# Attention phase: software-pipeline stage lags moved by one step, and the order of score and key matmuls within a TensorE step

A Trainium2 kernel in raw Bass, reviewed for correctness before it was run.

## The reference

~~~python
import numpy as np
import jax
import jax.numpy as jnp
def _softmax(x, axis=-1):
    return jax.nn.softmax(x, axis=axis)
def _gelu(x):
    return jax.nn.gelu(x, approximate=True)
def _silu(x):
    return jax.nn.silu(x)
def _sigmoid(x):
    return jax.nn.sigmoid(x)
def _layernorm(x, axis=-1, eps=1e-05):
    m = jnp.mean(x, axis=axis, keepdims=True)
    v = jnp.var(x, axis=axis, keepdims=True)
    return (x - m) / jnp.sqrt(v + eps)
def _scatter_add(tgt, idx, src, axis=0):
    return tgt.at[idx].add(src)
def _segment_sum(src, seg, n):
    return jax.ops.segment_sum(src, seg, n)
kernel_name = 'mk_flamingo_gated_d1_seqx_r2_308a24'
def setup_inputs(seed: int=0):
    np.random.seed(seed)
    _w = jnp.asarray
    def _rec_inputs():
        import jax
        import jax.numpy as jnp
        _rk = jax.random.key(seed)
        x = 7.22e-05 + 1 * jax.random.normal(jax.random.fold_in(_rk, 1), (4, 1024, 512), jnp.float32)
        _lenS = 1024 - jax.random.randint(jax.random.fold_in(_rk, 7), (4,), 0, max(1, 1024 // 4) + 1, jnp.int32)
        _lenS2 = 2048 - jax.random.randint(jax.random.fold_in(_rk, 8), (4,), 0, max(1, 2048 // 4) + 1, jnp.int32)
        _ctx_768P = jax.random.normal(jax.random.fold_in(_rk, 11), (4, 16, 384), jnp.float32)
        _ctx_768c = jax.random.dirichlet(jax.random.fold_in(_rk, 511), 0.3 * jnp.ones((16,), jnp.float32), (4, 2048))
        _ctx_768t = jnp.einsum('bsk,bkd->bsd', _ctx_768c, _ctx_768P)
        _ctx_768t = _ctx_768t * jax.lax.rsqrt(jnp.mean(jnp.square(_ctx_768t)) + 1e-12) * 0.953939
        ctx_768 = -0.000191848 + 0.999787 * (_ctx_768t + 0.3 * jax.random.normal(jax.random.fold_in(_rk, 611), (4, 2048, 384), jnp.float32))
        _g = jax.random.normal(jax.random.fold_in(_rk, 9001), (2, 1), jnp.float32)
        _g = jnp.sign(_g) * jnp.maximum(jnp.abs(_g), 1.0) + (_g == 0) * 1.0
        g_xattn = _g[0]
        g_ffn = _g[1]
        return (x, ctx_768, g_xattn, g_ffn)
    x, ctx_768, g_xattn, g_ffn = _rec_inputs()
    def _L0_xattn_setup():
        import jax, jax.numpy as jnp
        import numpy as np
        NUM_HEADS = 16
        CLAMP = 10000.0
        key = jax.random.key(seed)
        ks = jax.random.split(key, 8)
        B, Nq, Nkv, Cq, Ckv = (4, 1024, 1024, 512, 384)
        s_q = 1.0 / np.sqrt(Cq)
        s_kv = 1.0 / np.sqrt(Ckv)
        return {'query': jax.random.normal(ks[0], (B, Nq, Cq), jnp.float32), 'key_value': jax.random.normal(ks[1], (B, Nkv, Ckv), jnp.float32), 'Wq': jax.random.normal(ks[2], (Cq, Cq), jnp.float32) * s_q, 'bq': jnp.zeros((Cq,), jnp.float32), 'Wk': jax.random.normal(ks[3], (Ckv, Cq), jnp.float32) * s_kv, 'bk': jnp.zeros((Cq,), jnp.float32), 'Wv': jax.random.normal(ks[4], (Ckv, Cq), jnp.float32) * s_kv, 'bv': jnp.zeros((Cq,), jnp.float32), 'Wo': jax.random.normal(ks[5], (Cq, Cq), jnp.float32) * s_q, 'bo': jnp.zeros((Cq,), jnp.float32)}
    _L0_xattn_all = _L0_xattn_setup()
    _L0_xattn_in = {k: v for k, v in _L0_xattn_all.items() if k in ('Wq', 'bq', 'Wk', 'bk', 'Wv', 'bv', 'Wo', 'bo')}
    del _L0_xattn_all
    def _L0_ffn_setup():
        import jax, jax.numpy as jnp
        import numpy as np
        B, S, H, F, G = (8, 1024, 512, 2048, 128)
        EPS = 1e-05
        def _dequant(q, scales, g):
            K, N = q.shape
            w = (q.astype(jnp.float32) - 128.0).reshape(K // g, g, N) * scales[:, None, :]
            return w.reshape(K, N)
        key = jax.random.key(seed)
        ks = jax.random.split(key, 8)
        x = jax.random.normal(ks[0], (B, S, H), dtype=jnp.float32)
        ln_gamma = jnp.ones((H,), jnp.float32)
        ln_beta = jnp.zeros((H,), jnp.float32)
        fc1_q = jax.random.randint(ks[1], (H, F), 0, 128, dtype=jnp.int32)
        fc2_q = jax.random.randint(ks[2], (F, H), 0, 128, dtype=jnp.int32)
        fc1_scales = jax.random.uniform(ks[3], (H // G, F), jnp.float32) * 0.02 + 0.001
        fc2_scales = jax.random.uniform(ks[4], (F // G, H), jnp.float32) * 0.02 + 0.001
        fc1_bias = jax.random.normal(ks[5], (F,), jnp.float32) * 0.02
        fc2_bias = jax.random.normal(ks[6], (H,), jnp.float32) * 0.02
        return {'x': x, 'ln_gamma': ln_gamma, 'ln_beta': ln_beta, 'fc1_q': fc1_q, 'fc1_scales': fc1_scales, 'fc1_bias': fc1_bias, 'fc2_q': fc2_q, 'fc2_scales': fc2_scales, 'fc2_bias': fc2_bias}
    _L0_ffn_all = _L0_ffn_setup()
    _L0_ffn_in = {k: v for k, v in _L0_ffn_all.items() if k in ('ln_gamma', 'ln_beta', 'fc1_q', 'fc1_scales', 'fc1_bias', 'fc2_q', 'fc2_scales', 'fc2_bias')}
    del _L0_ffn_all
    return {'x': x, 'ctx_768': ctx_768, 'g_xattn': g_xattn, 'g_ffn': g_ffn, 'L0_xattn_Wq': _L0_xattn_in['Wq'], 'L0_xattn_bq': _L0_xattn_in['bq'], 'L0_xattn_Wk': _L0_xattn_in['Wk'], 'L0_xattn_bk': _L0_xattn_in['bk'], 'L0_xattn_Wv': _L0_xattn_in['Wv'], 'L0_xattn_bv': _L0_xattn_in['bv'], 'L0_xattn_Wo': _L0_xattn_in['Wo'], 'L0_xattn_bo': _L0_xattn_in['bo'], 'L0_ffn_ln_gamma': _L0_ffn_in['ln_gamma'], 'L0_ffn_ln_beta': _L0_ffn_in['ln_beta'], 'L0_ffn_fc1_q': _L0_ffn_in['fc1_q'], 'L0_ffn_fc1_scales': _L0_ffn_in['fc1_scales'], 'L0_ffn_fc1_bias': _L0_ffn_in['fc1_bias'], 'L0_ffn_fc2_q': _L0_ffn_in['fc2_q'], 'L0_ffn_fc2_scales': _L0_ffn_in['fc2_scales'], 'L0_ffn_fc2_bias': _L0_ffn_in['fc2_bias']}
def reference(x, ctx_768, g_xattn, g_ffn, L0_xattn_Wq, L0_xattn_bq, L0_xattn_Wk, L0_xattn_bk, L0_xattn_Wv, L0_xattn_bv, L0_xattn_Wo, L0_xattn_bo, L0_ffn_ln_gamma, L0_ffn_ln_beta, L0_ffn_fc1_q, L0_ffn_fc1_scales, L0_ffn_fc1_bias, L0_ffn_fc2_q, L0_ffn_fc2_scales, L0_ffn_fc2_bias):
    import jax
    import jax.numpy as jnp
    def _L0_xattn_ref(query, key_value, Wq, bq, Wk, bk, Wv, bv, Wo, bo):
        import jax, jax.numpy as jnp
        import numpy as np
        NUM_HEADS = 16
        CLAMP = 10000.0
        B, Nq, Cq = query.shape
        Nkv = key_value.shape[1]
        H = NUM_HEADS
        D = Cq // H
        scale = D ** (-0.5)
        q = (query @ Wq + bq).reshape(B, Nq, H, D).transpose(0, 2, 1, 3)
        k = (key_value @ Wk + bk).reshape(B, Nkv, H, D).transpose(0, 2, 1, 3)
        v = (key_value @ Wv + bv).reshape(B, Nkv, H, D).transpose(0, 2, 1, 3)
        attn = jnp.einsum('bhqd,bhkd->bhqk', q, k) * scale
        attn = jnp.clip(attn, -CLAMP, CLAMP)
        attn = jax.nn.softmax(attn, axis=-1)
        attn = jnp.where(jnp.any(jnp.isnan(attn)), jnp.asarray(1.0 / Nkv, attn.dtype), attn)
        x = jnp.einsum('bhqk,bhkd->bqhd', attn, v).reshape(B, Nq, Cq)
        return x @ Wo + bo
    def _L0_ffn_ref(x, ln_gamma, ln_beta, fc1_q, fc1_scales, fc1_bias, fc2_q, fc2_scales, fc2_bias):
        import jax, jax.numpy as jnp
        import numpy as np
        B, S, H, F, G = (8, 1024, 512, 2048, 128)
        EPS = 1e-05
        def _dequant(q, scales, g):
            K, N = q.shape
            w = (q.astype(jnp.float32) - 128.0).reshape(K // g, g, N) * scales[:, None, :]
            return w.reshape(K, N)
        residual = x
        mu = jnp.mean(x, axis=-1, keepdims=True)
        var = jnp.mean(jnp.square(x - mu), axis=-1, keepdims=True)
        h = (x - mu) * jax.lax.rsqrt(var + EPS) * ln_gamma + ln_beta
        hf = h.reshape(-1, H)
        w1 = _dequant(fc1_q, fc1_scales, G)
        y = hf @ w1 + fc1_bias
        y = jax.nn.silu(y)
        w2 = _dequant(fc2_q, fc2_scales, G)
        z = y @ w2 + fc2_bias
        return residual + 0.5 * z.reshape(residual.shape)
    x = x + jnp.tanh(g_xattn[0]) * _L0_xattn_ref(_layernorm(x, axis=-1), ctx_768, L0_xattn_Wq, L0_xattn_bq, L0_xattn_Wk, L0_xattn_bk, L0_xattn_Wv, L0_xattn_bv, L0_xattn_Wo, L0_xattn_bo)
    x = x + jnp.tanh(g_ffn[0]) * _L0_ffn_ref(_layernorm(x, axis=-1), L0_ffn_ln_gamma, L0_ffn_ln_beta, L0_ffn_fc1_q, L0_ffn_fc1_scales, L0_ffn_fc1_bias, L0_ffn_fc2_q, L0_ffn_fc2_scales, L0_ffn_fc2_bias)
    return x
_drawn_inputs = setup_inputs
def setup_inputs(seed=0):
    import zlib
    import numpy as np
    out = dict(_drawn_inputs(seed))
    spreads = {'L0_xattn_bq': (0.0, 0.8),
     'L0_xattn_bk': (0.0, 0.8),
     'L0_xattn_bv': (0.0, 0.457),
     'L0_xattn_bo': (0.0, 0.603),
     'L0_ffn_ln_gamma': (1.0, 0.2),
     'L0_ffn_ln_beta': (0.0, 0.1)}
    factors = {'L0_ffn_fc1_bias': 8.0, 'L0_ffn_fc2_bias': 8.0}
    for name, (base, spread) in spreads.items():
        noise = np.random.default_rng([zlib.crc32(name.encode()), seed]).standard_normal(out[name].shape)
        drawn = base * np.exp(spread * noise) if base else spread * noise
        out[name] = jnp.asarray(drawn.astype(out[name].dtype))
    for name, factor in factors.items():
        out[name] = (out[name] * factor).astype(out[name].dtype)
    return out
~~~

## The kernel before

This version passed the check below.

Parts that the change does not touch are left out, as marked.

~~~python
from contextlib import ExitStack
import concourse.bass as bass
from concourse import mybir
ALU = mybir.AluOpType
ACT = mybir.ActivationFunctionType
AX_X = mybir.AxisListType.X
F32 = mybir.dt.float32
F32R = mybir.dt.float32r
I32 = mybir.dt.int32
P = 128
BANK = 512
HEADS = 16
D = 32
CLAMP = 10000.0
EPS = 1e-5
ZERO_POINT = 128.0
W1_EARLY = 4
def need(eng, sem, value):
    if isinstance(value, int) and value <= 0:
        return
    eng.wait_ge(sem, value)
def wait_alone(eng, sem, value, passed):
# ... lines 23 to 39 left out
class Core:
    def __init__(self, nc, ctx):
        self.nc, self.ctx = nc, ctx
        self.ps = ctx.enter_context(nc.psum_tensor("ps", [P, 8, BANK], F32))
    def sb(self, ctx, name, shape, dt=F32):
        return ctx.enter_context(self.nc.sbuf_tensor(name, shape, dt))
    def sem(self, ctx, name):
        return ctx.enter_context(self.nc.semaphore(name))
# ... lines 48 to 55 left out
def project_queries(k, A, x, wq, bq, qT_d):
    nc, ps = k.nc, k.ps
    B, SQ, C = x.shape
    KT = C // P
    CH = B * SQ // BANK
    PER = SQ // BANK
    TT = BANK // P
    SCALE = float(D) ** -0.5
# ... lines 64 to 242 left out
def project_keys_values(k, A, ctx_in, wk, bk, wv, bv, kT_d, v_d):
    nc, ps = k.nc, k.ps
    B, SK, CK = ctx_in.shape
    C = wk.shape[1]
    KT, MT = CK // P, C // P
    CH = B * SK // BANK
    PER = SK // BANK
    TT = BANK // P
    OUT = MT + TT
# ... lines 252 to 344 left out
                        for n, (a, b, kt) in enumerate(parts):
                            mm = pe.matmul(ps[:, 4 + m, :], a[0][:, kt, P * m:P * (m + 1)], b[par][:, kt, :],
                                           start=(n == 0), stop=(n == len(parts) - 1))
                        mm.then_inc(kv_done, 1)
                    for t in range(TT):
                        need(pe, klo_done, MT * c + t + 1)
                        parts = [(a, b, kt) for kt in range(KT)
                                 for a, b in ((cT_hi, w_hi), (cT_hi, w_lo), (cT_lo, w_hi))]
                        for n, (a, b, kt) in enumerate(parts):
                            mm = pe.matmul(ps[:, 4 + t, :], a[par][:, kt, P * t:P * (t + 1)], b[1][:, kt, :],
                                           start=(n == 0), stop=(n == len(parts) - 1))
                        mm.then_inc(kv_done, 1)
            run_steps(pe, step, CH, 2, first=2, tail=1)
            pe.wait_ge(path, 5)
            for i in range(3):
                mm = pe.transpose(ps[0:1, 0, P * i:P * (i + 1)], ends[:, i:i + 1], A["ident"][:, :])
            mm.then_inc(path_pe, 1)
            pe.wait_ge(path, 10)
            pe.matmul(ps[:, 1, 0:1], one_row[:, :], pick[:, 2:3], start=True, stop=True).then_inc(path_pe, 1)
        @block.scalar
        def _(act):
            def step(base, slot):
                if (s := at(base, slot, 0, 2, CH)) is not None:
                    need(act, kv_done, OUT * (s - 1))
                    for kt in range(KT):
                        need(act, c_turned, KT * s + kt + 1)
                        act.activation(cT_hi[slot][:, kt, :], ps[:, kt, :], ACT.Identity).then_inc(chi_done, 1)
                if (c := at(base, slot, 1, 2, CH)) is not None:
                    par = (slot - 1) % 2
                    need(act, stored[par], 48 * (base + (slot - 1) // 2))
                    need(act, bound_done, 2 * MT * (c - 1))
                    if isinstance(c, int) and c == 0:
                        act.wait_ge(w_in, 64)
                    for m in range(MT):
                        need(act, kv_done, OUT * c + m + 1)
                        act.activation(k_hi[par][:, m, :], ps[:, 4 + m, :], ACT.Identity, bias=k_bias[:, m:m + 1]) \
                            .then_inc(khi_done, 1)
            run_steps(act, step, CH, 2, first=2, tail=1)
        @block.vector
        def _(dve):
            def prepare_weights():
                dve.wait_ge(w_in, 64)
                for i in range(2):
                    dve.tensor_copy(w_hi[i][:, :, :], w[i][:, :, :]).then_inc(setup, 1)
                for i in range(2):
                    dve.wait_ge(setup, i + 1)
                    dve.tensor_tensor(w_lo[i][:, :, :], w[i][:, :, :], w_hi[i][:, :, :].bitcast(F32),
                                      ALU.subtract).then_inc(setup, 1)
            def step(base, slot):
                if (s := at(base, slot, 0, 2, CH)) is not None:
                    need(dve, kv_done, OUT * (s - 1))
                    for kt in range(KT):
                        need(dve, chi_done, KT * s + kt + 1)
                        dve.tensor_tensor(cT_lo[slot][:, kt, :], ps[:, kt, :], cT_hi[slot][:, kt, :].bitcast(F32),
                                          ALU.subtract).then_inc(clo_done, 1)
                    if isinstance(s, int) and s == 0:
                        prepare_weights()
                if (c := at(base, slot, 1, 2, CH)) is not None:
                    par = (slot - 1) % 2
                    need(dve, stored[par], 48 * (base + (slot - 1) // 2))
                    for m in range(MT):
                        dve.wait_ge(khi_done, MT * c + m + 1)
                        hi = k_hi[par][:, m, :].bitcast(F32)
                        dve.scalar_tensor_tensor(k_lo[par][:, m, :], ps[:, 4 + m, :], k_bias[:, m:m + 1], hi,
                                                 ALU.add, ALU.subtract).then_inc(klo_done, 1)
                        need(dve, finite_done, MT * c + m)
                        dve.scalar_tensor_tensor(A["not_finite"][:, :], hi, 0.0, A["not_finite"][:, :], ALU.mult,
                                                 ALU.add).then_inc(finite_done, 1)
                    for t in range(TT):
                        dve.wait_ge(kv_done, OUT * c + MT + t + 1)
                        dve.tensor_tensor(v_out[par][:, :, D * t:D * (t + 1)],
                                          ps[:, 4 + t, :].rearrange("p (h d) -> p h d", d=D),
                                          v_bias[:, :].rearrange("p (h d) -> p h d", d=D), ALU.add) \
                            .then_inc(v_done, 1)
            run_steps(dve, step, CH, 2, first=2, tail=1)
            dve.wait_ge(finite_done, MT * CH)
            dve.wait_ge(bound_done, 2 * MT * CH)
            dve.tensor_reduce(ends[:, 0:1], A["q_sq_sum"][:, :], AX_X, ALU.max).then_inc(path, 1)
            dve.tensor_reduce(ends[:, 1:2], A["k_sq_sum"][:, :], AX_X, ALU.max).then_inc(path, 1)
            dve.tensor_reduce(ends[:, 3:4], A["not_finite"][:, :], AX_X, ALU.add).then_inc(path, 1)
            dve.memset(one_row[:, :], 1.0).then_inc(path, 1)
            dve.wait_ge(path, 4)
            dve.tensor_tensor(ends[:, 2:3], ends[:, 3:4], ends[:, 3:4], ALU.not_equal).then_inc(path, 1)
            dve.wait_ge(path_pe, 1)
            dve.tensor_reduce(found[:, 0:3], ps[0:1, 0, 0:3 * P].rearrange("p (i n) -> p i n", n=P), AX_X,
                              ALU.max).then_inc(path, 1)
            dve.wait_ge(path, 6)
            dve.tensor_tensor(pick[:, 0:1], found[:, 0:1], found[:, 1:2], ALU.mult).then_inc(path, 1)
            dve.wait_ge(path, 7)
            dve.tensor_scalar(pick[:, 1:2], pick[:, 0:1], (0.99 * CLAMP / D) ** 2, None, ALU.is_gt).then_inc(path, 1)
            dve.tensor_scalar(pick[:, 2:3], found[:, 2:3], -CLAMP, CLAMP, ALU.mult, ALU.add).then_inc(path, 1)
            dve.wait_ge(path, 9)
            dve.tensor_tensor(A["clip_path"][:, :], pick[:, 1:2], found[:, 2:3], ALU.max).then_inc(path, 1)
            dve.wait_ge(path_pe, 2)
            dve.tensor_copy(A["clip_high"][:, :], ps[:, 1, 0:1]).then_inc(path, 1)
            dve.wait_ge(path, 11)
            dve.tensor_scalar(A["clip_low"][:, :], A["clip_high"][:, :], -1.0, None, ALU.mult).then_inc(path, 1)
def attend(k, A, shape, qT_d, kT_d, v_d, oT_d, sum_d, inv_d, w1_raw, fc1_q, fc1_scales, w1_loaded):
    nc, ps = k.nc, k.ps
    B, SQ, SK = shape
    N_HEADS = B * HEADS
    HALVES = SQ // BANK
    QT = BANK // P
    PER_HEAD = HALVES * QT
    BUFS = 3
    UNROLL = BUFS * PER_HEAD
    BODY = UNROLL // QT
    STEPS = N_HEADS * PER_HEAD
    UNITS = N_HEADS * HALVES
    KVT = SK // P
    TURN, KEYS, PV, SUMS, FOLD = 6, 7, (10, 11), 12, 13
    TAIL = FOLD + 1 - QT
    RING = 3
    SPLITS = 6
    GP_ADDS = 5
    PARTS = 3 * D
    assert SK == 4 * BANK and HALVES == 2 and KVT == 16
    assert BODY * KVT % RING == 0
    def key_bank(lane, kv):
        return 4 + (KVT * lane + kv) % RING
    def unit_at(base, slot, lag):
        if at(base, slot, lag, UNROLL, STEPS) is None:
            return None, None, None
        return BODY * base + (slot - lag) // QT, (slot - lag) // QT % BODY, (slot - lag) % QT
    with ExitStack() as ctx:
        sb = lambda name, shape, dt=F32: k.sb(ctx, "at_" + name, shape, dt)
        sem = lambda name: k.sem(ctx, "at_" + name)
        k_stack = [sb(f"k_stack{i}", [P, SK], F32R) for i in range(BUFS)]
        q_stack = [sb(f"q_stack{i}", [P, SQ], F32R) for i in range(BUFS)]
        v_head = [sb(f"v_head{i}", [P, KVT, D]) for i in range(BUFS)]
        probT = [sb(f"probT{i}", [P, KVT, BANK]) for i in range(2)]
        gp_sum = [sb(f"gp_sum{i}", [P, 2, BANK]) for i in range(2)]
        half_max = sb("half_max", [P, BODY * QT, 2])
        row_max = sb("row_max", [P, QT])
        neg_pair = sb("neg_pair", [P, QT, 2])
        neg_lo = sb("neg_lo", [P, QT, 1])
        neg = sb("neg", [P, D], F32R)
        turned = [sb(f"turned{i}", [P, D]) for i in range(HALVES)]
        partial = sb("partial", [P, BANK])
        result = [sb(f"result{i}", [P, BANK]) for i in range(2)]
        ident_r = sb("ident_r", [P, P], F32R)
        ones = sb("ones", [P, D])
        ones_wide = sb("ones_wide", [P, BANK])
        clipped = sb("clipped", [P, 2 * BANK])
        wide = sb("wide", [P, 2, QT, P], F32R)
        neg_rows = [sb(f"neg_rows{i}", [P, BANK]) for i in range(2)]
        shifted = [sb(f"shifted{i}", [P, BANK]) for i in range(2)]
        const = sem("const")
        qk_loaded = [sem(f"qk_loaded{i}") for i in range(BUFS)]
        v_loaded = [sem(f"v_loaded{i}") for i in range(BUFS)]
        score_done = sem("score_done")
        max_done = sem("max_done")
        split_done = sem("split_done")
        row_loaded = sem("row_loaded")
        row_turned = sem("row_turned")
        row_copied = sem("row_copied")
        tile_done = sem("tile_done")
        clip_done = sem("clip_done")
        shift_done = sem("shift_done")
        exp_done = sem("exp_done")
        gp_added = sem("gp_added")
        pv_done = sem("pv_done")
        partial_done = sem("partial_done")
        partial_read = sem("partial_read")
        fold_done = sem("fold_done")
        gather_done = sem("gather_done")
        stored = [sem(f"stored{i}") for i in range(2)]
        sums_in = sem("sums_in")
        inverted = sem("inverted")
        block = ctx.enter_context(nc.Block())
        EARLY = N_HEADS - HEADS
        early_sums = [t[0:EARLY * HALVES, :] for t in (clipped[:, 0:BANK], clipped[:, BANK:2 * BANK], ones_wide)]
        def by_path(eng, steps):
            clipping = eng.value_load(A["clip_path"][0:1, 0:1], min_val=0, max_val=1)
            with eng.If(clipping > 0):
                steps(eng, True)
            with eng.Else():
                steps(eng, False)
        @block.gpsimd
        def _(pool):
            def step(base, lane):
                unit = BODY * base + lane
                if isinstance(unit, int) and unit >= UNITS:
                    return
                pairs = probT[lane % 2]
                need(pool, fold_done, unit - 1)
                pool.wait_ge(exp_done, KVT * unit + 4)
                pool.tensor_tensor(gp_sum[lane % 2][:, :, :], pairs[:, 0:2, :], pairs[:, 2:4, :], ALU.add) \
                    .then_inc(gp_added, 1)
                for i in range(1, GP_ADDS):
                    pool.wait_ge(exp_done, KVT * unit + 2 * i + 4)
                    pool.wait_ge(gp_added, GP_ADDS * unit + i)
                    pool.tensor_tensor(gp_sum[lane % 2][:, :, :], gp_sum[lane % 2][:, :, :],
                                       pairs[:, 2 * i + 2:2 * i + 4, :], ALU.add).then_inc(gp_added, 1)
            pool.memset(ones[:, :], 1.0).then_inc(const, 1)
            pool.memset(ones_wide[:, :], 1.0).then_inc(const, 1)
            run_steps(pool, step, UNITS, BODY, first=1)
        @block.sync
        def _(sp):
            def lay_out_maxima(head, slot, half):
                unit = HALVES * head + half
                sp.wait_ge(split_done, SPLITS * (unit + 1))
                rows = q_stack[slot][PARTS:PARTS + 2, BANK * half:BANK * (half + 1)].bitcast(F32) \
                    .rearrange("w (t g r) -> w t g r", t=QT, g=P // D)
                for g in range(P // D):
                    block = turned[half][D * g:D * g + 2 * QT, :]
                    sp.dma_start(rows[:, :, g, :], block).then_inc(row_loaded, 16)
            def step(base, slot):
                if (n := at(base, slot, 0, BUFS, N_HEADS)) is not None:
                    need(sp, tile_done, HALVES * KVT * (n - BUFS + 1))
                    r = bass.ds(D * n, D)
                    for g in range(3):
                        rows = slice(D * g, D * (g + 1))
                        sp.dma_start(q_stack[slot][rows, :].bitcast(F32), qT_d[g // 2][r, :]) \
                            .then_inc(qk_loaded[slot], 16)
                        sp.dma_start(k_stack[slot][rows, :].bitcast(F32), kT_d[g % 2][r, :]) \
                            .then_inc(qk_loaded[slot], 16)
                    need(sp, pv_done, HALVES * (n - BUFS + 1))
                    sp.dma_start(v_head[slot][:, :, :].rearrange("p t d -> p (t d)"),
                                 v_d[bass.ds(n, 1)].rearrange("h p n -> (h p) n")).then_inc(v_loaded[slot], 16)
                if (n := at(base, slot, 2, BUFS, N_HEADS)) is not None:
# ... lines 566 to 568 left out
                    for half in range(HALVES):
                        if last and half == 0:
                            load_early_sums()
                        if last and half == 1:
                            sp.wait_ge(inverted, 3)
                            sp.dma_start(inv_d[0:EARLY, :].rearrange("h (a n) -> (h a) n", n=BANK), early_sums[0]) \
                                .then_inc(sums_in, 16)
                        sp.wait_ge(gather_done, HALVES * n + half + 1)
                        cols = slice(BANK * half, BANK * (half + 1))
                        sp.dma_start(oT_d[bass.ds(D * n, D), cols], result[half][0:D, :]).then_inc(stored[half], 16)
                        for i in range(3):
                            sp.dma_start(sum_d[i][bass.ds(n, 1), cols], result[half][D * (i + 1):D * (i + 1) + 1, :]) \
                                .then_inc(stored[half], 16)
                if (n := at(base, slot, 1, BUFS, N_HEADS)) is not None:
                    lay_out_maxima(n, (slot - 1) % BUFS, 0)
            def load_early_sums():
                for half in range(HALVES):
                    sp.wait_ge(stored[half], 64 * EARLY)
                sp.wait_ge(const, 4 + 2 * BUFS)
                sp.wait_ge(max_done, 2 * STEPS)
                for i in range(3):
                    sp.dma_start(early_sums[i], sum_d[i][0:EARLY, :].rearrange("h (a n) -> (h a) n", n=BANK)) \
                        .then_inc(sums_in, 16)
            run_steps(sp, step, N_HEADS, BUFS, first=2, tail=BUFS)
            sp.wait_ge(row_loaded, 64 * UNITS)
            for half in range(HALVES):
                sp.wait_ge(stored[half], 64 * N_HEADS)
            sp.wait_ge(sums_in, 64)
        def pe_steps(pe, clipping):
            def scores(base, slot, n):
                s = at(base, slot, 0, UNROLL, STEPS)
                if s is None:
                    return
                buf = slot // PER_HEAD
                rows = slice(P * (slot % PER_HEAD), P * (slot % PER_HEAD + 1))
                if n == 0 and slot % PER_HEAD == 0:
                    pe.wait_ge(qk_loaded[buf], 96 * base + 96)
                if n % 2 == 0:
                    need(pe, max_done, 2 * (s - 1) + n // 2 + 1)
                mm = pe.matmul(ps[:, n, :], q_stack[buf][0:PARTS, rows],
                               k_stack[buf][0:PARTS, BANK * n:BANK * (n + 1)], start=True, stop=True)
                if n % 2:
                    mm.then_inc(score_done, 1)
            def keys(base, slot, i):
                unit, lane, r = unit_at(base, slot, KEYS)
                if unit is None:
                    return
                kv = 4 * r + i
                buf, rows = lane // HALVES, PARTS if clipping else PARTS + 2
                if kv == 0:
                    pe.wait_ge(row_loaded, 64 * (unit + 1))
                    if clipping:
                        pe.wait_ge(row_copied, unit + 1)
                need(pe, exp_done, KVT * unit + kv - RING + 1)
                q = BANK * (lane % HALVES)
                pe.matmul(ps[:, key_bank(lane, kv), :],
                          k_stack[buf][0:rows, P * kv:P * (kv + 1)], q_stack[buf][0:rows, q:q + BANK],
                          start=True, stop=True).then_inc(tile_done, 1)
            def spread_maxima(base, slot):
                unit, lane, r = unit_at(base, slot, TURN)
                if unit is None or r or not clipping:
                    return
                pe.wait_ge(split_done, SPLITS * (unit + 1))
                need(pe, gather_done, unit - 1)
                for t in range(QT):
                    cols = slice(P * t, P * (t + 1))
                    for part in range(2):
                        mm = pe.matmul(ps[:, 7, cols], wide[:, part, t, :], ident_r[:, :],
                                       start=(part == 0), stop=(part == 1))
                mm.then_inc(row_turned, 1)
            def values(base, slot, lag, rounds):
                unit, lane, r = unit_at(base, slot, lag)
                if unit is None or r:
                    return
                buf = lane // HALVES
                pe.wait_ge(exp_done, KVT * unit + 4 * rounds[-1] + 4)
                if rounds[0] == 0:
                    n_loads = (BODY * base + (slot - lag) // QT) // HALVES // BUFS if isinstance(base, int) else \
                        base + (slot - lag) // UNROLL
                    pe.wait_ge(v_loaded[buf], 16 * n_loads + 16)
                    need(pe, gather_done, unit)
                    if clipping and not (isinstance(unit, int) and unit + 1 >= UNITS):
                        pe.wait_ge(row_copied, unit + 2)
                for r in rounds:
                    for g in range(4):
                        mm = pe.matmul(ps[D * g:D * (g + 1), 7, :], v_head[buf][:, 4 * r + g, :],
                                       probT[lane % 2][:, 4 * r + g, :], start=(r == 0), stop=(r == QT - 1))
                if rounds[-1] == QT - 1:
                    mm.then_inc(pv_done, 1)
            def fold_values(base, slot):
                unit, lane, r = unit_at(base, slot, SUMS)
                if unit is None or r:
                    return
                pe.wait_ge(partial_done, unit + 1)
                pe.matmul(ps[0:D, 7, :], A["fold"][:, :], partial[:, :], start=True, stop=True)
                for g in range(1, 4):
                    mm = pe.matmul(ps[D * g:D * (g + 1), 7, :], ones[:, :], probT[lane % 2][:, KVT - 5 + g, :],
                                   start=True, stop=False)
                mm.then_inc(partial_read, 1)
            def last_sums(base, slot):
                unit, lane, r = unit_at(base, slot, FOLD)
                if unit is None or r:
                    return
                pe.wait_ge(gp_added, GP_ADDS * (unit + 1))
                for g, tile in ((1, probT[lane % 2][:, KVT - 1, :]), (2, gp_sum[lane % 2][:, 0, :]),
                                (3, gp_sum[lane % 2][:, 1, :])):
                    mm = pe.matmul(ps[D * g:D * (g + 1), 7, :], ones[:, :], tile, start=False, stop=True)
                mm.then_inc(fold_done, 1)
            def step(base, slot):
                scores(base, slot, 0)
                keys(base, slot, 0)
                scores(base, slot, 1)
                keys(base, slot, 1)
                spread_maxima(base, slot)
                values(base, slot, PV[0], (0, 1))
                values(base, slot, PV[1], (2, 3))
                fold_values(base, slot)
                last_sums(base, slot)
                scores(base, slot, 2)
                keys(base, slot, 2)
                scores(base, slot, 3)
                keys(base, slot, 3)
            run_steps(pe, step, STEPS, UNROLL, first=1, tail=TAIL)
        @block.tensor
        def _(pe):
            pe.wait_ge(const, 4 + 2 * BUFS)
            by_path(pe, pe_steps)
        def act_steps(act, clipping):
            def exps(base, slot, i):
                unit, lane, r = unit_at(base, slot, KEYS)
                if unit is None:
                    return
                kv = 4 * r + i
                if kv == 0:
                    need(act, fold_done, unit - 1)
                    need(act, gp_added, GP_ADDS * (unit - 1))
                if clipping:
                    act.wait_ge(shift_done, KVT * unit + kv + 1)
                    src = shifted[kv % 2][:, :]
                else:
                    act.wait_ge(tile_done, KVT * unit + kv + 1)
                    src = ps[:, key_bank(lane, kv), :]
                act.activation(probT[lane % 2][:, kv, :], src, ACT.Exp).then_inc(exp_done, 1)
            def copy_maxima(base, slot):
                unit, lane, r = unit_at(base, slot, TURN)
                if unit is None or r or not clipping:
                    return
                act.wait_ge(row_turned, unit + 1)
                need(act, shift_done, KVT * (unit - 1))
                act.copy(neg_rows[lane % 2][:, :], ps[:, 7, :]).then_inc(row_copied, 1)
            def copy_partial(base, slot):
                unit, lane, r = unit_at(base, slot, PV[1])
                if unit is None or r:
                    return
                act.wait_ge(pv_done, unit + 1)
                need(act, partial_read, unit)
                act.copy(partial[:, :], ps[:, 7, :]).then_inc(partial_done, 1)
            def gather(base, slot):
                unit, lane, r = unit_at(base, slot, FOLD)
                if unit is None or r:
                    return
                act.wait_ge(fold_done, unit + 1)
                heads_before = (BODY * base + (slot - FOLD) // QT) // HALVES if isinstance(base, int) else \
                    BUFS * base + (slot - FOLD) // PER_HEAD
                need(act, stored[lane % 2], 64 * heads_before)
                act.copy(result[lane % 2][:, :], ps[:, 7, :]).then_inc(gather_done, 1)
            def step(base, slot):
                exps(base, slot, 0)
                exps(base, slot, 1)
                copy_partial(base, slot)
                copy_maxima(base, slot)
                gather(base, slot)
                exps(base, slot, 2)
                exps(base, slot, 3)
            run_steps(act, step, STEPS, UNROLL, first=1, tail=TAIL)
        @block.scalar
        def _(act):
            act.dma_start(w1_raw[1][:, :, :], fc1_q.rearrange("(k p) n -> p k n", p=P)).then_inc(w1_loaded, 16)
            act.dma_start(w1_raw[0][:, :], fc1_scales.rearrange("k n -> (k n)").partition_broadcast(P)) \
                .then_inc(w1_loaded, 16)
            by_path(act, act_steps)
        def dve_steps(dve, clipping):
            def maxima(slot, s, half):
                dve.wait_ge(score_done, 2 * s + half + 1)
                dst = half_max[:, slot, half:half + 1]
                src = ps[:, 2 * half:2 * half + 2, :].rearrange("p b n -> p (b n)")
                if clipping:
                    need(dve, max_done, 2 * s + half)
                    dve.tensor_scalar(clipped[:, :], src, A["clip_high"][:, 0:1], None, ALU.min, ALU.max,
                                      accum_out=dst).then_inc(max_done, 1)
                else:
                    dve.tensor_reduce(dst, src, AX_X, ALU.max).then_inc(max_done, 1)
            def split_maxima(base, slot):
                if slot % QT != QT - 1 or at(base, slot, 0, UNROLL, STEPS) is None:
                    return
                unit, first = BODY * base + slot // QT, slot - (QT - 1)
                n = SPLITS * unit
                half = slot // QT % HALVES
                pair = half_max[:, first:first + QT, :]
                dve.wait_ge(max_done, 2 * QT * (unit + 1))
                need(dve, split_done, n)
                if clipping:
                    dve.scalar_tensor_tensor(row_max[:, :], pair[:, :, 0], A["clip_low"][:, 0:1], pair[:, :, 1],
                                             ALU.max, ALU.max).then_inc(split_done, 1)
                    dve.wait_ge(split_done, n + 1)
                    need(dve, row_turned, unit)
                    dve.tensor_scalar(neg[:, 0:QT], row_max[:, :], -1.0, None, ALU.mult).then_inc(split_done, 1)
                    dve.wait_ge(split_done, n + 2)
                    dve.scalar_tensor_tensor(neg[:, QT:2 * QT], row_max[:, :], -1.0, neg[:, 0:QT].bitcast(F32),
                                             ALU.mult, ALU.subtract).then_inc(split_done, 1)
                    dve.wait_ge(split_done, n + 3)
                    for part in range(2):
                        dve.tensor_copy(wide[:, part, :, :], neg[:, QT * part:QT * (part + 1)].bitcast(F32).unsqueeze(2)
                                        .to_broadcast([P, QT, P])).then_inc(split_done, 1)
                else:
                    dve.tensor_reduce(neg_pair[:, :, 0], pair, AX_X, ALU.max, negate=True).then_inc(split_done, 1)
                    dve.tensor_reduce(neg_pair[:, :, 1].bitcast(F32R), pair, AX_X, ALU.max).then_inc(split_done, 1)
                    dve.tensor_reduce(neg[:, 0:QT], pair, AX_X, ALU.max, negate=True).then_inc(split_done, 1)
                    dve.wait_ge(split_done, n + 2)
                    dve.tensor_reduce(neg_lo[:, :, 0], neg_pair[:, :, :], AX_X, ALU.add).then_inc(split_done, 1)
                    dve.wait_ge(split_done, n + 4)
                    dve.tensor_reduce(neg[:, QT:2 * QT], neg_lo[:, :, :], AX_X, ALU.max).then_inc(split_done, 1)
                dve.wait_ge(split_done, n + 5)
                need(dve, row_loaded, 64 * (unit - 1))
                dve.transpose(turned[half][:, :], neg[:, :].bitcast(F32)).then_inc(split_done, 1)
            def shift(base, slot, i):
                unit, lane, r = unit_at(base, slot, KEYS)
                if unit is None or not clipping:
                    return
                kv = 4 * r + i
                n = KVT * unit + kv
# ... lines 800 to 858 left out
def project_out(k, A, x, oT_d, sum_d, inv_d, wo, bo, g_attn, g_ffn, x1_d, x_keep, w1_raw, w1, w1_loaded, ff_in):
    nc, ps = k.nc, k.ps
    B, SQ, C = x.shape
    KT, TT = C // P, BANK // P
    CH = B * SQ // BANK
    STORED = CH - 2
    PER = SQ // BANK
# ... lines 866 to 1078 left out
def feed_forward(k, A, x1_d, x_in, raws, weights, fc2_q, fc2_scales, out):
    nc, ps = k.nc, k.ps
    R, _, C = x1_d.shape
    KT, TT = C // P, BANK // P
    w1, w2 = weights
    F = w1[0].shape[2]
    FT = F // P
    CH = R // TT
    UNROLL = 2 * FT
    STEPS = CH * FT
    LAG = 2
    GROUP = 4
    W2_AHEAD = 3
    out_rows = out.rearrange("b (t p) c -> (b t) p c", p=P)
    with ExitStack() as ctx:
# ... lines 1094 to 1130 left out
        COEFS, NORM, TURN = 5, 6, 10
        SECOND = 2
# ... lines 1133 to 1180 left out
        def _(pe):
            def step(base, slot):
                if (s := at(base, slot, 0, UNROLL, STEPS)) is not None:
# ... lines 1184 to 1196 left out
                    mm.then_inc(first_done, 1)
                    if TURN <= f < TURN + KT and (c := next_chunk(base, slot)) is not None:
                        turn(pe, c, f - TURN)
                if (e := at(base, slot, LAG, UNROLL, STEPS)) is not None:
                    f = (slot - LAG) % FT
# ... lines 1202 to 1227 left out
        def _(act):
            def step(base, slot):
                if (s := at(base, slot, 0, UNROLL, STEPS)) is not None:
# ... lines 1231 to 1235 left out
                    if isinstance(s, int) and s < FT:
                        for piece in due[f]:
                            round_weight(act, *piece)
                        if f == SECOND:
                            second_norm_roots(act, A, small, last_tiles, end, root)
                    if TURN <= f < TURN + KT and (c := next_chunk(base, slot)) is not None:
                        shape_h(act, c, f - TURN)
            for kt in range(KT):
                shape_h(act, 0, kt)
# ... lines 1245 to 1256 left out
        def _(dve):
# ... lines 1258 to 1291 left out
            def step(base, slot):
                if (s := at(base, slot, 0, UNROLL, STEPS)) is not None:
# ... lines 1294 to 1308 left out
                    if c is not None:
# ... lines 1310 to 1312 left out
                        if NORM <= f < NORM + TT:
                            norm(par, c, f - NORM)
                            keep(par, c, f - NORM)
                        if TURN <= f < TURN + KT:
                            split_h(par, c, f - TURN)
                if (slot - LAG) % FT == FT - 1 and at(base, slot, LAG, UNROLL, STEPS) is not None:
                    chunk = 2 * base + (slot - LAG) // FT
# ... lines 1320 to 1340 left out
def gated_cross_attention_block(nc, x, ctx_768, g_xattn, g_ffn, wq, bq, wk, bk, wv, bv, wo, bo,
                                ln_gamma, ln_beta, fc1_q, fc1_scales, fc1_bias, fc2_q, fc2_scales, fc2_bias, out):
    B, SQ, C = x.shape
    SK = ctx_768.shape[1]
    F = fc1_q.shape[1]
    ROWS = B * SQ // P
    def dram(name, shape):
        return nc.dram_tensor(name, shape, F32, kind="Internal").ap()
# ... lines 1349 to 1355 left out
    with ExitStack() as ctx:
        k = Core(nc, ctx)
        A = {name: k.sb(ctx, name, shape, dt) for name, shape, dt in (
# ... lines 1359 to 1376 left out
_INS = ['x', 'ctx_768', 'g_xattn', 'g_ffn', 'L0_xattn_Wq', 'L0_xattn_bq', 'L0_xattn_Wk', 'L0_xattn_bk',
# ... lines 1378 to 1380 left out
_OUTS = [((4, 1024, 512), 'float32')]
def kernel(**inputs):
# ... lines 1383 to 1388 left out
    for name in _INS:
        a = _np.ascontiguousarray(inputs[name])
        arrays[f"in_{name}_dram"] = a
        args.append(nc.dram_tensor(f"in_{name}_dram", a.shape, _mybir.dt.from_np(a.dtype), kind="ExternalInput").ap())
    for i, (shape, dtype) in enumerate(_OUTS):
        dt = _mybir.dt.from_np(_np.dtype(dtype))
        args.append(nc.dram_tensor(f"out_{i}_dram", shape, dt, kind="ExternalOutput").ap())
# ... lines 1396 to 1400 left out
~~~

## The change

The attention loop is a software pipeline: raw scores and row maxima run at lag 0, and the transposed key tiles, exponentials, value products and sums follow at fixed lags. The change delays every later stage by one step, so the split maxima have a whole extra step to travel through the DVE transpose and the layout DMAs before the key matmuls need them. Within a step TensorE now issues each pair of score matmuls back to back, so VectorE can start its maximum earlier. `TAIL` follows from `FOLD`, so the drain grows by one step.

~~~diff
--- before.py
+++ after.py
@@ -451,9 +451,9 @@
     BODY = UNROLL // QT
     STEPS = N_HEADS * PER_HEAD
     UNITS = N_HEADS * HALVES
     KVT = SK // P
-    TURN, KEYS, PV, SUMS, FOLD = 6, 7, (10, 11), 12, 13
+    TURN, KEYS, PV, SUMS, FOLD = 7, 8, (11, 12), 13, 14
     TAIL = FOLD + 1 - QT
     RING = 3
     SPLITS = 6
     GP_ADDS = 5
@@ -675,19 +675,19 @@
                     mm = pe.matmul(ps[D * g:D * (g + 1), 7, :], ones[:, :], tile, start=False, stop=True)
                 mm.then_inc(fold_done, 1)
             def step(base, slot):
                 scores(base, slot, 0)
+                scores(base, slot, 1)
                 keys(base, slot, 0)
-                scores(base, slot, 1)
                 keys(base, slot, 1)
                 spread_maxima(base, slot)
                 values(base, slot, PV[0], (0, 1))
                 values(base, slot, PV[1], (2, 3))
                 fold_values(base, slot)
                 last_sums(base, slot)
                 scores(base, slot, 2)
+                scores(base, slot, 3)
                 keys(base, slot, 2)
-                scores(base, slot, 3)
                 keys(base, slot, 3)
             run_steps(pe, step, STEPS, UNROLL, first=1, tail=TAIL)
         @block.tensor
         def _(pe):
~~~

## The check

The check is the build for the chip, then a run in the instruction-level simulator with its race detector on. The run must end, and the outputs must be finite and agree with the reference within bounds. The ways it can end:

A. it passes
B. a data race: two accesses to the same memory (SBUF, PSUM or DRAM) that nothing orders, a PSUM bank conflict among them
C. a semaphore race: a wait that different increments can meet, or an increment or clear that is not ordered with a wait and can change what the wait sees
D. deadlock or hang: instructions wait on each other for ever, whether the build finds the cycle, the simulator stops, or the run times out
E. NaN or inf turns up in an output or on the way
F. wrong values: finite, but they differ from the reference by more than the check allows
G. a read of memory that was never written or still holds another tile's data, or an access out of bounds
H. the build refuses the kernel: no space, an operand or instruction that the hardware rules do not allow, or a check of the builder such as low-precision accumulation
I. the chip stops the program with an error

## The review, before the run

Sizes: `UNROLL` = 24 steps, `BODY` = 6 units, `STEPS` = 512, `UNITS` = 128. Unit u has its scores in slots 4u..4u+3. Its keys now start at slot 4u+8 (before, 4u+7).

**Score banks 0-3.** `scores(1)` and `scores(3)` contain no wait. The wait on `max_done` in `scores(0)` or `scores(2)` covers both banks of the pair. Issuing the odd one earlier adds no blocking and no bank conflict. `score_done` counts are unchanged. Safe.

**Key banks 4-6, bank 7, probT, gp_sum, partial, result.** TURN, KEYS, PV, SUMS and FOLD all move by one, so their mutual order stays. `spread_maxima(u+1)` still shares a slot with the first `values(u)` and precedes it. Safe.

**Tail.** The last fold is at 508+14 = 522, and 512+`TAIL` = 523 slots. `n_loads` and `heads_before` use floor division and stay right for `slot < lag`. Safe.

**Head buffers.** The load of head i needs `pv_done` of unit 2i-5, now at slot 8i-8. Scores of head i start at 8i, so there is no deadlock. On the clip path, `need(dve, row_turned, unit)` in split u waits for a spread now in slot 4u+3. TensorE issues that spread before `scores(2)` of the slot, and the split needs those scores anyway. Safe.

**`row_loaded`.** This is the doubtful place. One semaphore counts the layout DMAs of all units, four per unit: `sp.dma_start(rows[:, :, g, :], block).then_inc(row_loaded, 16)`. TensorE waits `pe.wait_ge(row_loaded, 64 * (unit + 1))`. The count names unit u only if each DMA of unit u+1 is ordered after that wait or after layout u has landed. The page "DMA: Bandwidth & Descriptors" of the Trainium skill warns of this: with two DMAs in flight on one semaphore, the later one's engine completions can fill the earlier one's count.

SyncE issues the layout of unit u+1 after `sp.wait_ge(split_done, SPLITS * (unit + 1))`. That split needs all maxima of step 4(u+1)+3 = 4u+7, hence `scores(3)` of slot 4u+7.

- Before: keys of unit u began in slot 4u+7, and `keys(0)` stood ahead of `scores(1)`, `scores(2)` and `scores(3)`. Split u+1 could finish only after TensorE had passed the `row_loaded` wait for unit u. The two DMA groups were ordered.
- After: keys of unit u begin in slot 4u+8. All scores of slot 4u+7 are issued before that wait. Split u+1 no longer implies that layout u has landed.

Other edges do not replace it. The DVE guard `need(dve, row_loaded, 64 * (unit - 1))` in split u+1 covers only layout u-1. SyncE has no wait on `row_loaded` until the end.

The case is concrete at the start. Layout 0 goes out after split 0 (slot 3). Layout 1 goes out after split 1 (slot 7), and the head-2 load before it has waits of zero or less. The wait `row_loaded >= 64` for unit 0 sits in slot 8, so increments of layouts 0 and 1 can both count towards 64.

In the steady state an even unit's layout is held back by pv and keys waits only before an odd successor: `pv_done(2i-3)` comes after `keys(2i-2)`. That reading assumes that left-out lines 566-568 put half 1 at lag 2 and the results at lag 3. The odd-to-even case has only gather(2i-5), slot 8i-6, against keys(2i-3), slot 8i-4. It stays open.

In real time the earlier DMAs probably land first, so values would come out right. A race detector that judges by ordering still sees a wait that different increments can meet. The other load and store semaphores here are split per buffer or parity, or separated by a wait.

**Numerics, shapes, dtypes.** Unchanged. The test data should take the unclipped path.

Least trust: `row_loaded` with `KEYS = 8`.

A 13%, B 7%, C 70%, D 5%, E 1%, F 2%, G 1%, H 1%, I 0%.

Forecast: C

## The result

The version failed with a semaphore race.

~~~text
SemaphoreRace: SP (I-3300) increments semaphore 149:at_row_loaded from 64 to 80 and is not ordered after PE (I-5635)'s wait for it >= 64, which can be met by SP (I-3288) (incremented it to 16), SP (I-3289) (incremented it to 32), SP (I-3290) (incremented it to 48), SP (I-3291) (incremented it to 64) and also by SP (I-3289) (incremented it to 32), SP (I-3290) (incremented it to 48), SP (I-3291) (incremented it to 64) and this update: on hardware the wait may pass after either.
~~~

## The repair

A later version passed the same check. Against the failing version:

~~~diff
--- before.py
+++ after.py
@@ -489,19 +489,19 @@
         wide = sb("wide", [P, 2, QT, P], F32R)
         neg_rows = [sb(f"neg_rows{i}", [P, BANK]) for i in range(2)]
         shifted = [sb(f"shifted{i}", [P, BANK]) for i in range(2)]
         const = sem("const")
         qk_loaded = [sem(f"qk_loaded{i}") for i in range(BUFS)]
         v_loaded = [sem(f"v_loaded{i}") for i in range(BUFS)]
         score_done = sem("score_done")
         max_done = sem("max_done")
         split_done = sem("split_done")
-        row_loaded = sem("row_loaded")
+        row_loaded = [sem(f"row_loaded{i}") for i in range(HALVES)]
         row_turned = sem("row_turned")
         row_copied = sem("row_copied")
         tile_done = sem("tile_done")
         clip_done = sem("clip_done")
         shift_done = sem("shift_done")
         exp_done = sem("exp_done")
         gp_added = sem("gp_added")
         pv_done = sem("pv_done")
         partial_done = sem("partial_done")
@@ -542,19 +542,19 @@
         @block.sync
         def _(sp):
             def lay_out_maxima(head, slot, half):
                 unit = HALVES * head + half
                 sp.wait_ge(split_done, SPLITS * (unit + 1))
                 rows = q_stack[slot][PARTS:PARTS + 2, BANK * half:BANK * (half + 1)].bitcast(F32) \
                     .rearrange("w (t g r) -> w t g r", t=QT, g=P // D)
                 for g in range(P // D):
                     block = turned[half][D * g:D * g + 2 * QT, :]
-                    sp.dma_start(rows[:, :, g, :], block).then_inc(row_loaded, 16)
+                    sp.dma_start(rows[:, :, g, :], block).then_inc(row_loaded[half], 16)
             def step(base, slot):
                 if (n := at(base, slot, 0, BUFS, N_HEADS)) is not None:
                     need(sp, tile_done, HALVES * KVT * (n - BUFS + 1))
                     r = bass.ds(D * n, D)
                     for g in range(3):
                         rows = slice(D * g, D * (g + 1))
                         sp.dma_start(q_stack[slot][rows, :].bitcast(F32), qT_d[g // 2][r, :]) \
                             .then_inc(qk_loaded[slot], 16)
                         sp.dma_start(k_stack[slot][rows, :].bitcast(F32), kT_d[g % 2][r, :]) \
@@ -584,20 +584,20 @@
             def load_early_sums():
                 for half in range(HALVES):
                     sp.wait_ge(stored[half], 64 * EARLY)
                 sp.wait_ge(const, 4 + 2 * BUFS)
                 sp.wait_ge(max_done, 2 * STEPS)
                 for i in range(3):
                     sp.dma_start(early_sums[i], sum_d[i][0:EARLY, :].rearrange("h (a n) -> (h a) n", n=BANK)) \
                         .then_inc(sums_in, 16)
             run_steps(sp, step, N_HEADS, BUFS, first=2, tail=BUFS)
-            sp.wait_ge(row_loaded, 64 * UNITS)
             for half in range(HALVES):
+                sp.wait_ge(row_loaded[half], 64 * N_HEADS)
                 sp.wait_ge(stored[half], 64 * N_HEADS)
             sp.wait_ge(sums_in, 64)
         def pe_steps(pe, clipping):
             def scores(base, slot, n):
                 s = at(base, slot, 0, UNROLL, STEPS)
                 if s is None:
                     return
                 buf = slot // PER_HEAD
                 rows = slice(P * (slot % PER_HEAD), P * (slot % PER_HEAD + 1))
@@ -610,19 +610,19 @@
                 if n % 2:
                     mm.then_inc(score_done, 1)
             def keys(base, slot, i):
                 unit, lane, r = unit_at(base, slot, KEYS)
                 if unit is None:
                     return
                 kv = 4 * r + i
                 buf, rows = lane // HALVES, PARTS if clipping else PARTS + 2
                 if kv == 0:
-                    pe.wait_ge(row_loaded, 64 * (unit + 1))
+                    pe.wait_ge(row_loaded[lane % HALVES], 64 * (BUFS * base + (slot - KEYS) // PER_HEAD + 1))
                     if clipping:
                         pe.wait_ge(row_copied, unit + 1)
                 need(pe, exp_done, KVT * unit + kv - RING + 1)
                 q = BANK * (lane % HALVES)
                 pe.matmul(ps[:, key_bank(lane, kv), :],
                           k_stack[buf][0:rows, P * kv:P * (kv + 1)], q_stack[buf][0:rows, q:q + BANK],
                           start=True, stop=True).then_inc(tile_done, 1)
             def spread_maxima(base, slot):
                 unit, lane, r = unit_at(base, slot, TURN)
@@ -783,19 +783,19 @@
                 else:
                     dve.tensor_reduce(neg_pair[:, :, 0], pair, AX_X, ALU.max, negate=True).then_inc(split_done, 1)
                     dve.tensor_reduce(neg_pair[:, :, 1].bitcast(F32R), pair, AX_X, ALU.max).then_inc(split_done, 1)
                     dve.tensor_reduce(neg[:, 0:QT], pair, AX_X, ALU.max, negate=True).then_inc(split_done, 1)
                     dve.wait_ge(split_done, n + 2)
                     dve.tensor_reduce(neg_lo[:, :, 0], neg_pair[:, :, :], AX_X, ALU.add).then_inc(split_done, 1)
                     dve.wait_ge(split_done, n + 4)
                     dve.tensor_reduce(neg[:, QT:2 * QT], neg_lo[:, :, :], AX_X, ALU.max).then_inc(split_done, 1)
                 dve.wait_ge(split_done, n + 5)
-                need(dve, row_loaded, 64 * (unit - 1))
+                need(dve, row_loaded[half], 64 * (BUFS * base + slot // PER_HEAD))
                 dve.transpose(turned[half][:, :], neg[:, :].bitcast(F32)).then_inc(split_done, 1)
             def shift(base, slot, i):
                 unit, lane, r = unit_at(base, slot, KEYS)
                 if unit is None or not clipping:
                     return
                 kv = 4 * r + i
                 n = KVT * unit + kv
                 dve.wait_ge(tile_done, n + 1)
                 need(dve, exp_done, n - 1)
~~~

## Why

The line that causes the fault is `TURN, KEYS, PV, SUMS, FOLD = 7, 8, (11, 12), 13, 14`. It breaks an ordering on which the single semaphore `row_loaded` depended.

The layout of unit u's maxima is four DMAs, each with `.then_inc(row_loaded, 16)`. TensorE waits `pe.wait_ge(row_loaded, 64 * (unit + 1))` before the first key matmul of unit u. That count stands for layout u only if each DMA of layout u+1 is ordered after the wait or after layout u has landed.

SyncE issues layout u+1 after `sp.wait_ge(split_done, SPLITS * (unit + 1))` for unit u+1. That split needs every maximum of the unit, so it needs `scores(base, slot, 3)` of slot 4(u+1)+3 = 4u+7.

- With `KEYS` = 7, the wait for unit u stood in slot 4u+7, in `keys(base, slot, 0)`, ahead of `scores(base, slot, 3)`. Split u+1 could finish only after TensorE had passed the wait.
- With `KEYS` = 8, the wait stands in slot 4u+8. TensorE issues all scores of slot 4u+7 before it. Split u+1 then no longer orders layout u+1 after the wait, and for unit 0 no other line shown does.

The message fits unit 0. I-3288 to I-3291 take the semaphore from 0 to 64, so they are the first four increments, layout 0. I-3300 takes it from 64 to 80, so it is the fifth, the first DMA of layout 1. The wait for `>= 64` is `64 * (unit + 1)` with unit 0. The tool shows that 64 can also be reached by three DMAs of layout 0 and the first of layout 1, with I-3288 missing. Between the two layouts SyncE issues the loads of head 2, whose `need` values are zero and add no wait.

The changed order of `scores` and `keys` inside `step` is not the cause. With `KEYS` = 7 and the new order, `keys(base, slot, 0)` still precedes `scores(base, slot, 3)`. With `KEYS` = 8 and the old order, the fault remains. Both follow from the code; no run of either is shown.

The DVE line `need(dve, row_loaded, 64 * (unit - 1))` was exposed as well. In split 2 it waits for 64 while layout 1 may be in flight. The run did not report it.

The repair keeps the new lags and the new order and makes `row_loaded` one semaphore per half. The next increments on a given semaphore then come from layout u+2.

- Split u+2 needs scores of slot 4u+11, which TensorE issues after its wait in slot 4u+8.
- DVE waits `need(dve, row_loaded[half], 64 * (BUFS * base + slot // PER_HEAD))` before the transpose that layout u+2 waits for. That threshold is 64 times the head number, so layout u has landed in full.

This is a cure, because, by the code, no wait on `row_loaded` can now be met by a mix of two layouts. All hunks belong together: the declaration, the increment, the two rewritten thresholds, and the final wait, which becomes `64 * N_HEADS` per half. `lane % HALVES` picks the right semaphore because `BODY` is 6, an even number. No run of a single hunk is shown.

Not settled: whether I-5635 lies in the clipping or the unclipped copy of the TensorE program, both of which hold this wait; and which later units were exposed, since the lines that lay out half 1 are left out.

## On a chip

It can do harm on a chip: by the code, the unclipped key matmuls could read rows `PARTS:PARTS + 2` of `q_stack` before layout u has landed and so use wrong maxima. The Trainium skill, "DMA: Bandwidth & Descriptors", says that with two DMAs in flight on one semaphore the later one can fill the earlier one's count, and that SP-issued DMAs on fewer than 16 engines post part of their 16 at once. How often layout u would still be in flight is not shown; layout u+1 follows several steps later, so it may be rare.

## The review in hindsight

The review named the cause and chose the right letter. The deciding step was placing the wait against the scores of the next unit's split: "All scores of slot 4u+7 are issued before that wait. Split u+1 no longer implies that layout u has landed." Its concrete case, layouts 0 and 1 both counting towards 64 in slot 8, is the pair that the tool reported.

There is one real flaw. It says of the DVE guard `need(dve, row_loaded, 64 * (unit - 1))` that in split u+1 it "covers only layout u-1". That takes the guard as sound for layout u-1. It waits on the same shared counter, though, and in split 2 layout 1 can be in flight while layout 0 is not known to have landed, so it too can be met by a mix of increments. The review treated it as an edge that was too weak, where it was a second exposed wait. The repair rewrites that line as well.

The review cleared the new matmul order for the score banks and named `KEYS = 8` as the place of least trust, but in its `row_loaded` part it did not say outright that the lag alone causes the fault.

## What to carry to other kernels

When a pipeline lag changes, list every semaphore that several DMA groups share. For each wait on it, ask what keeps the next group from being issued before that wait has passed. An ordering that came only from a consumer's place in a step can vanish when the consumer moves one step later, though every count stays right. Giving each in-flight group its own semaphore, with thresholds counted per semaphore, removed the fault here without giving up the new schedule.
